# GNN kernel: ordering of the Pool engine's set-up fills, staging of gather indices in the edge passes, and the transposes and score-buffer ordering in the attention pass

A Trainium2 kernel in raw Bass, reviewed for correctness before it was run.

## The reference

~~~python
import numpy as np
import jax
import jax.numpy as jnp
def _softmax(x, axis=-1):
    return jax.nn.softmax(x, axis=axis)
def _gelu(x):
    return jax.nn.gelu(x, approximate=True)
def _silu(x):
    return jax.nn.silu(x)
def _sigmoid(x):
    return jax.nn.sigmoid(x)
def _layernorm(x, axis=-1, eps=1e-05):
    m = jnp.mean(x, axis=axis, keepdims=True)
    v = jnp.var(x, axis=axis, keepdims=True)
    return (x - m) / jnp.sqrt(v + eps)
def _scatter_add(tgt, idx, src, axis=0):
    return tgt.at[idx].add(src)
def _segment_sum(src, seg, n):
    return jax.ops.segment_sum(src, seg, n)
kernel_name = 'mk_gnn_resnorm_d4_gnn_r32_a03d55'
def setup_inputs(seed: int=0):
    np.random.seed(seed)
    _w = jnp.asarray
    def _rec_inputs():
        import jax
        import jax.numpy as jnp
        _gk = jax.random.key(seed)
        x = -0.000202 + 1 * jax.random.normal(jax.random.fold_in(_gk, 1), (3125, 64), jnp.float32)
        _s = jax.random.randint(jax.random.fold_in(_gk, 2), (50000,), 0, 3125, jnp.int32)
        _d = jax.random.randint(jax.random.fold_in(_gk, 3), (50000,), 0, 3125, jnp.int32)
        _loop = jnp.arange(3125, dtype=jnp.int32)
        src = jnp.concatenate([_s, _d, _loop])
        dst = jnp.concatenate([_d, _s, _loop])
        _o = jnp.argsort(dst, stable=True)
        src = src[_o]
        dst = dst[_o]
        edge_attr_64 = 7.68618e-05 + 1.00005 * jax.random.normal(jax.random.fold_in(_gk, 13), (103125, 64), jnp.float32)
        edge_weight = jax.random.uniform(jax.random.fold_in(_gk, 15), (103125,), jnp.float32, 0.0, 1)
        return (x, src, dst, edge_attr_64, edge_weight)
    x, src, dst, edge_attr_64, edge_weight = _rec_inputs()
    def _L0_gnn_setup():
        import jax, jax.numpy as jnp
        import numpy as np
        N_NODES = 3125
        N_EDGES = 31250
        D_IN = 64
        D_OUT = 64
        key = jax.random.key(seed)
        k_x, k_ei, k_ea, k_w, k_b = jax.random.split(key, 5)
        x = jax.random.normal(k_x, (N_NODES, D_IN), dtype=jnp.float32)
        edge_index = jax.random.randint(k_ei, (2, N_EDGES), 0, N_NODES, dtype=jnp.int64)
        edge_attr = jax.random.normal(k_ea, (N_EDGES, D_IN), dtype=jnp.float32)
        bound = 1.0 / np.sqrt(D_IN)
        W = jax.random.uniform(k_w, (D_OUT, D_IN), dtype=jnp.float32, minval=-bound, maxval=bound)
        b = jax.random.uniform(k_b, (D_OUT,), dtype=jnp.float32, minval=-bound, maxval=bound)
        eps = jnp.zeros((), dtype=jnp.float32)
        return {'x': x, 'edge_index': edge_index, 'edge_attr': edge_attr, 'W': W, 'b': b, 'eps': eps}
    _L0_gnn_all = _L0_gnn_setup()
    _L0_gnn_in = {k: v for k, v in _L0_gnn_all.items() if k in ('W', 'b', 'eps')}
    del _L0_gnn_all
    def _L1_gnn_setup():
        import jax, jax.numpy as jnp
        import numpy as np
        import math
        N_NODES = 3125
        D = 64
        N_EDGES = 40000
        LN_EPS = 1e-05
        key = jax.random.key(seed)
        ks = jax.random.split(key, 8)
        x = jax.random.normal(ks[0], (N_NODES, D), dtype=jnp.float32)
        edge_index = jax.random.randint(ks[1], (2, N_EDGES), 0, N_NODES, dtype=jnp.int64)
        limit = 0.1 * math.sqrt(6.0 / (D + D))
        qk_w = jax.random.uniform(ks[2], (D, D), dtype=jnp.float32, minval=-limit, maxval=limit)
        v_w = jax.random.uniform(ks[3], (D, D), dtype=jnp.float32, minval=-limit, maxval=limit)
        o_w = jax.random.uniform(ks[4], (D, D), dtype=jnp.float32, minval=-limit, maxval=limit)
        qk_b = jnp.zeros((D,), dtype=jnp.float32)
        v_b = jnp.zeros((D,), dtype=jnp.float32)
        o_b = jnp.zeros((D,), dtype=jnp.float32)
        ln_g = jnp.ones((D,), dtype=jnp.float32)
        ln_b = jnp.zeros((D,), dtype=jnp.float32)
        return {'x': x, 'edge_index': edge_index, 'qk_w': qk_w, 'qk_b': qk_b, 'v_w': v_w, 'v_b': v_b, 'o_w': o_w, 'o_b': o_b, 'ln_g': ln_g, 'ln_b': ln_b}
    _L1_gnn_all = _L1_gnn_setup()
    _L1_gnn_in = {k: v for k, v in _L1_gnn_all.items() if k in ('qk_w', 'qk_b', 'v_w', 'v_b', 'o_w', 'o_b', 'ln_g', 'ln_b')}
    del _L1_gnn_all
    def _L2_gnn_setup():
        import jax, jax.numpy as jnp
        import numpy as np
        N_NODES = 3125
        N_EDGES = 50000
        DIM = 64
        LAYERS = 2
        key = jax.random.key(seed)
        k1, k2, k3, k4 = jax.random.split(key, 4)
        h = jax.random.normal(k1, (N_NODES, DIM), dtype=jnp.float32)
        w = jax.random.uniform(k2, (N_EDGES,), dtype=jnp.float32)
        src = jax.random.randint(k3, (N_EDGES,), 0, N_NODES, dtype=jnp.int32)
        dst = jax.random.randint(k4, (N_EDGES,), 0, N_NODES, dtype=jnp.int32)
        return {'h': h, 'w': w, 'src': src, 'dst': dst}
    _L2_gnn_all = _L2_gnn_setup()
    _L2_gnn_in = {k: v for k, v in _L2_gnn_all.items() if k in ()}
    del _L2_gnn_all
    def _L3_gnn_setup():
        import jax, jax.numpy as jnp
        import numpy as np
        N = 2048
        E = 32768
        DIN = 64
        DOUT = 64
        def _linear(x, W, b):
            return x @ W.T + b
        def _mean_agg(h, norm, src, dst, n_nodes):
            msg = (h * norm)[src]
            summed = jax.ops.segment_sum(msg, dst, num_segments=n_nodes)
            deg = jax.ops.segment_sum(jnp.ones((dst.shape[0],), h.dtype), dst, num_segments=n_nodes)
            return summed / jnp.maximum(deg, 1.0)[:, None]
        key = jax.random.key(seed)
        ks = jax.random.split(key, 16)
        inp = {'feat': jax.random.normal(ks[0], (N, DIN), dtype=jnp.float32), 'norm': jax.random.uniform(ks[1], (N, 1), dtype=jnp.float32), 'src': jax.random.randint(ks[2], (E,), 0, N, dtype=jnp.int32), 'dst': jax.random.randint(ks[3], (E,), 0, N, dtype=jnp.int32)}
        s = 0.05
        inp['W_self'] = jax.random.normal(ks[4], (DOUT, DIN)) * s
        inp['b_self'] = jnp.zeros((DOUT,), jnp.float32)
        inp['W_self_high'] = jax.random.normal(ks[5], (DOUT, DIN)) * s
        inp['b_self_high'] = jnp.zeros((DOUT,), jnp.float32)
        inp['W_neigh'] = jax.random.normal(ks[6], (DOUT, DIN)) * s
        inp['b_neigh'] = jnp.zeros((DOUT,), jnp.float32)
        inp['W_neigh_high'] = jax.random.normal(ks[7], (DOUT, DIN)) * s
        inp['b_neigh_high'] = jnp.zeros((DOUT,), jnp.float32)
        inp['W_id'] = jax.random.normal(ks[8], (DOUT, DIN)) * s
        inp['b_id'] = jnp.zeros((DOUT,), jnp.float32)
        inp['w_att_low'] = jax.random.normal(ks[9], (1, DOUT)) * s
        inp['w_att_high'] = jax.random.normal(ks[10], (1, DOUT)) * s
        inp['w_att_mlp'] = jax.random.normal(ks[11], (1, DOUT)) * s
        inp['W_att'] = jax.random.normal(ks[12], (3, 3)) * s
        return inp
    _L3_gnn_all = _L3_gnn_setup()
    _L3_gnn_in = {k: v for k, v in _L3_gnn_all.items() if k in ('W_self', 'b_self', 'W_self_high', 'b_self_high', 'W_neigh', 'b_neigh', 'W_neigh_high', 'b_neigh_high', 'W_id', 'b_id', 'w_att_low', 'w_att_high', 'w_att_mlp', 'W_att')}
    del _L3_gnn_all
    return {'x': x, 'src': src, 'dst': dst, 'edge_attr_64': edge_attr_64, 'edge_weight': edge_weight, 'L0_gnn_W': _L0_gnn_in['W'], 'L0_gnn_b': _L0_gnn_in['b'], 'L0_gnn_eps': _L0_gnn_in['eps'], 'L1_gnn_qk_w': _L1_gnn_in['qk_w'], 'L1_gnn_qk_b': _L1_gnn_in['qk_b'], 'L1_gnn_v_w': _L1_gnn_in['v_w'], 'L1_gnn_v_b': _L1_gnn_in['v_b'], 'L1_gnn_o_w': _L1_gnn_in['o_w'], 'L1_gnn_o_b': _L1_gnn_in['o_b'], 'L1_gnn_ln_g': _L1_gnn_in['ln_g'], 'L1_gnn_ln_b': _L1_gnn_in['ln_b'], 'L3_gnn_W_self': _L3_gnn_in['W_self'], 'L3_gnn_b_self': _L3_gnn_in['b_self'], 'L3_gnn_W_self_high': _L3_gnn_in['W_self_high'], 'L3_gnn_b_self_high': _L3_gnn_in['b_self_high'], 'L3_gnn_W_neigh': _L3_gnn_in['W_neigh'], 'L3_gnn_b_neigh': _L3_gnn_in['b_neigh'], 'L3_gnn_W_neigh_high': _L3_gnn_in['W_neigh_high'], 'L3_gnn_b_neigh_high': _L3_gnn_in['b_neigh_high'], 'L3_gnn_W_id': _L3_gnn_in['W_id'], 'L3_gnn_b_id': _L3_gnn_in['b_id'], 'L3_gnn_w_att_low': _L3_gnn_in['w_att_low'], 'L3_gnn_w_att_high': _L3_gnn_in['w_att_high'], 'L3_gnn_w_att_mlp': _L3_gnn_in['w_att_mlp'], 'L3_gnn_W_att': _L3_gnn_in['W_att']}
def reference(x, src, dst, edge_attr_64, edge_weight, L0_gnn_W, L0_gnn_b, L0_gnn_eps, L1_gnn_qk_w, L1_gnn_qk_b, L1_gnn_v_w, L1_gnn_v_b, L1_gnn_o_w, L1_gnn_o_b, L1_gnn_ln_g, L1_gnn_ln_b, L3_gnn_W_self, L3_gnn_b_self, L3_gnn_W_self_high, L3_gnn_b_self_high, L3_gnn_W_neigh, L3_gnn_b_neigh, L3_gnn_W_neigh_high, L3_gnn_b_neigh_high, L3_gnn_W_id, L3_gnn_b_id, L3_gnn_w_att_low, L3_gnn_w_att_high, L3_gnn_w_att_mlp, L3_gnn_W_att):
    import jax
    import jax.numpy as jnp
    def _L0_gnn_ref(x, edge_index, edge_attr, W, b, eps):
        import jax, jax.numpy as jnp
        import numpy as np
        N_NODES = 3125
        N_EDGES = 31250
        D_IN = 64
        D_OUT = 64
        src = edge_index[0]
        dst = edge_index[1]
        msg = jax.nn.relu(x[src] + edge_attr)
        agg = jax.ops.segment_sum(msg, dst, num_segments=x.shape[0])
        h = (1.0 + eps) * x + agg
        out = h @ W.T + b
        return jax.nn.relu(out)
    def _L1_gnn_ref(x, edge_index, qk_w, qk_b, v_w, v_b, o_w, o_b, ln_g, ln_b):
        import jax, jax.numpy as jnp
        import numpy as np
        import math
        N_NODES = 3125
        D = 64
        N_EDGES = 40000
        LN_EPS = 1e-05
        n = x.shape[0]
        qk = x @ qk_w.T + qk_b
        v = x @ v_w.T + v_b
        src = edge_index[0]
        dst = edge_index[1]
        scores = jnp.sum(qk[dst] * qk[src], axis=-1) / math.sqrt(v.shape[-1])
        scores = jnp.clip(scores, -5.0, 5.0)
        seg_max = jax.ops.segment_max(scores, dst, num_segments=n)
        e = jnp.exp(scores - seg_max[dst])
        seg_sum = jax.ops.segment_sum(e, dst, num_segments=n)
        attn = e / seg_sum[dst]
        out = jax.ops.segment_sum(attn[:, None] * v[src], dst, num_segments=n)
        out = out @ o_w.T + o_b
        h = out + x
        mu = jnp.mean(h, axis=-1, keepdims=True)
        var = jnp.mean(jnp.square(h - mu), axis=-1, keepdims=True)
        h = (h - mu) * jax.lax.rsqrt(var + LN_EPS)
        return h * ln_g + ln_b
    def _L2_gnn_ref(h, w, src, dst):
        import jax, jax.numpy as jnp
        import numpy as np
        N_NODES = 3125
        N_EDGES = 50000
        DIM = 64
        LAYERS = 2
        N = h.shape[0]
        deg = jnp.maximum(jax.ops.segment_sum(w, dst, num_segments=N), 1.0)
        norm = deg[:, None] ** (-0.5)
        embs = [h]
        for _ in range(LAYERS):
            h_norm = h * norm
            m = h_norm[src] * w[:, None]
            neigh_sum = jax.ops.segment_sum(m, dst, num_segments=N)
            h = neigh_sum * norm
            embs.append(h)
        return jnp.mean(jnp.stack(embs, axis=1), axis=1)
    def _L3_gnn_ref(feat, norm, src, dst, W_self, b_self, W_self_high, b_self_high, W_neigh, b_neigh, W_neigh_high, b_neigh_high, W_id, b_id, w_att_low, w_att_high, w_att_mlp, W_att):
        import jax, jax.numpy as jnp
        import numpy as np
        N = 2048
        E = 32768
        DIN = 64
        DOUT = 64
        def _linear(x, W, b):
            return x @ W.T + b
        def _mean_agg(h, norm, src, dst, n_nodes):
            msg = (h * norm)[src]
            summed = jax.ops.segment_sum(msg, dst, num_segments=n_nodes)
            deg = jax.ops.segment_sum(jnp.ones((dst.shape[0],), h.dtype), dst, num_segments=n_nodes)
            return summed / jnp.maximum(deg, 1.0)[:, None]
        n = feat.shape[0]
        self_low = jax.nn.relu(_linear(feat, W_self, b_self))
        self_high = jax.nn.relu(_linear(feat, W_self_high, b_self_high))
        neigh_low = _mean_agg(jax.nn.relu(_linear(feat, W_neigh, b_neigh)), norm, src, dst, n)
        neigh_high = _mean_agg(jax.nn.relu(_linear(feat, W_neigh_high, b_neigh_high)), norm, src, dst, n)
        low = self_low + neigh_low
        high = self_high - neigh_high
        identity = jax.nn.relu(_linear(feat, W_id, b_id))
        logits = jnp.concatenate([low @ w_att_low.T, high @ w_att_high.T, identity @ w_att_mlp.T], axis=1)
        att = jax.nn.softmax(jax.nn.sigmoid(logits) @ W_att.T / 3.0, axis=1)
        rst = 3.0 * (att[:, 0:1] * low + att[:, 1:2] * high + att[:, 2:3] * identity)
        return rst
    edge_index = jnp.stack([src, dst])
    deg = jnp.maximum(jax.ops.segment_sum(jnp.ones(dst.shape, jnp.float32), dst, num_segments=3125), 1.0)
    deg_isqrt = deg ** (-0.5)
    x = _layernorm(x + _L0_gnn_ref(x, edge_index, edge_attr_64, L0_gnn_W, L0_gnn_b, L0_gnn_eps), axis=-1)
    x = _layernorm(x + _L1_gnn_ref(x, edge_index, L1_gnn_qk_w, L1_gnn_qk_b, L1_gnn_v_w, L1_gnn_v_b, L1_gnn_o_w, L1_gnn_o_b, L1_gnn_ln_g, L1_gnn_ln_b), axis=-1)
    x = _layernorm(x + _L2_gnn_ref(x, edge_weight, src, dst), axis=-1)
    x = _layernorm(x + _L3_gnn_ref(x, deg_isqrt[:, None], src, dst, L3_gnn_W_self, L3_gnn_b_self, L3_gnn_W_self_high, L3_gnn_b_self_high, L3_gnn_W_neigh, L3_gnn_b_neigh, L3_gnn_W_neigh_high, L3_gnn_b_neigh_high, L3_gnn_W_id, L3_gnn_b_id, L3_gnn_w_att_low, L3_gnn_w_att_high, L3_gnn_w_att_mlp, L3_gnn_W_att), axis=-1)
    return x
_drawn_inputs = setup_inputs
def setup_inputs(seed=0):
    import zlib
    import numpy as np
    out = dict(_drawn_inputs(seed))
    spreads = {'L1_gnn_qk_b': (0.0, 2.0),
     'L1_gnn_v_b': (0.0, 0.8),
     'L1_gnn_o_b': (0.0, 0.1),
     'L1_gnn_ln_g': (1.0, 0.2),
     'L1_gnn_ln_b': (0.0, 0.1),
     'L3_gnn_b_self': (0.0, 0.1),
     'L3_gnn_b_self_high': (0.0, 0.1),
     'L3_gnn_b_neigh': (0.0, 0.638),
     'L3_gnn_b_neigh_high': (0.0, 0.631),
     'L3_gnn_b_id': (0.0, 0.1)}
    factors = {'edge_weight': 42.453,
     'L0_gnn_b': 6.469,
     'L1_gnn_qk_w': 8.0,
     'L1_gnn_v_w': 8.0,
     'L1_gnn_o_w': 5.806,
     'L3_gnn_w_att_low': 64.0,
     'L3_gnn_w_att_high': 64.0,
     'L3_gnn_w_att_mlp': 64.0,
     'L3_gnn_W_att': 64.0}
    for name, (base, spread) in spreads.items():
        noise = np.random.default_rng([zlib.crc32(name.encode()), seed]).standard_normal(out[name].shape)
        drawn = base * np.exp(spread * noise) if base else spread * noise
        out[name] = jnp.asarray(drawn.astype(out[name].dtype))
    for name, factor in factors.items():
        out[name] = (out[name] * factor).astype(out[name].dtype)
    return out
~~~

## The kernel before

This version failed with a data race:

~~~text
RaceCondition: Serialization hazard (Pool instruction with Q7 core 0 writing SBUF partitions 64-79 then Pool instruction with Q7 core 4 writing SBUF partitions 64-79): the earlier instruction is Pool instruction #12 and engine Pool is only synchronized with Pool instructions through #9 when the current instruction issues; two Q7 cores both reading, or both writing, the same 16 SBUF partitions at the same time can corrupt data and hang the Pool engine (seen on trn2 hardware). Make the Pool engine wait for the earlier instruction's completion before it issues the current one.
Earlier instruction:
I-109 :  PL Memset out=[dt.float32@h_t_set+204800:[[3200, 1], [1, 3200]]] mode=Const constant=1065353216  update:S[made]++1
Current instruction:
I-110 :  PL Memset out=[dt.float32@msg_set:[[2112, 128], [1, 2112]]] mode=Const constant=1065353216  update:S[made]++1
~~~

Parts that the change does not touch are left out, as marked.

~~~python
from contextlib import ExitStack
import concourse.bass as bass
from concourse import mybir
P = 128
D = 64
NODES = 3125
EDGES = 103125
CHUNKS = -(-NODES // P)
NPAD = CHUNKS * P
LAST_NODES = NODES - (CHUNKS - 1) * P
FULL_TILES = EDGES // P
TILES = -(-EDGES // P)
TAIL_EDGES = EDGES - FULL_TILES * P
G = 8
GROUPS = -(-TILES // G)
LAST_TILES = TILES - (GROUPS - 1) * G
U = 4
ROUNDS = (GROUPS - 1) // U
TBLK = -(-TILES // P)
LAST_BLK_TILES = FULL_TILES - (TBLK - 1) * P
TCOLS = TBLK * P
AGG = NPAD + P
BANK = 512
PER_BANK = BANK // P
assert GROUPS == ROUNDS * U + 1 and TCOLS >= (GROUPS + 2) * G
F32 = mybir.dt.float32
I32 = mybir.dt.int32
ALU = mybir.AluOpType
ACT = mybir.ActivationFunctionType
AX_X = mybir.AxisListType.X
DVE_ONLY = (mybir.EngineType.DVE,)
PE_ONLY = (mybir.EngineType.PE,)
LN_EPS = 1e-5
IN_RANGE = "a first destination is a node's number"
LINEAR = [("L0_gnn_W", "L0_gnn_b"), ("L1_gnn_qk_w", "L1_gnn_qk_b"), ("L1_gnn_v_w", "L1_gnn_v_b"),
          ("L3_gnn_W_neigh", "L3_gnn_b_neigh"), ("L3_gnn_W_neigh_high", "L3_gnn_b_neigh_high"),
          ("L3_gnn_W_self", "L3_gnn_b_self"), ("L3_gnn_W_self_high", "L3_gnn_b_self_high"),
          ("L3_gnn_W_id", "L3_gnn_b_id"), ("L1_gnn_o_w", None)]
W_L0, W_QK, W_V, W_NEIGH, W_SELF, W_ID, W_O = 0, 1, 2, 3, 5, 7, 8
ROWS = ["L1_gnn_o_b", "L1_gnn_ln_g", "L1_gnn_ln_b", "L3_gnn_w_att_low", "L3_gnn_w_att_high",
        "L3_gnn_w_att_mlp"]
R_OB, R_LNG, R_LNB, R_ATT = 0, 1, 2, 3
def gnn_program(nc, ins, out):
    with ExitStack() as ctx:
        def sb(name, shape, dt=F32):
            return ctx.enter_context(nc.sbuf_tensor(name, shape, dt))
        def sem(name):
            return ctx.enter_context(nc.semaphore(name))
        qkv_table = nc.dram_tensor("qkv_table", [NPAD, 2 * D], F32, kind="Internal").ap()
        h0_table = nc.dram_tensor("h0_table", [NPAD, D], F32, kind="Internal").ap()
        h1_table = nc.dram_tensor("h1_table", [NPAD, D], F32, kind="Internal").ap()
        neigh_table = nc.dram_tensor("neigh_table", [NPAD, 2 * D], F32, kind="Internal").ap()
        ident = sb("ident", [P, P])
        iota_i = sb("iota_i", [P, P], I32)
        iota = sb("iota", [P, P])
        src_idx = sb("src_idx", [P, TCOLS], I32)
        dst_rel = sb("dst_rel", [P, TCOLS])
        weight = sb("weight", [P, TCOLS])
        first_dst = sb("first_dst", [1, GROUPS * G], I32)
        w_stage = sb("w_stage", [D, len(LINEAR), D])
        w_t = sb("w_t", [D + 1, 8, D])
        o_t = sb("o_t", [D + 1, D + 1])
        rows = sb("rows", [P, len(ROWS), D])
        w_att = sb("w_att", [P, 9])
# ... lines 65 to 78 left out
        rdeg = sb("rdeg", [P, CHUNKS])
        x_t = sb("x_t", [D + 1, NPAD])
        h_t = sb("h_t", [D + 1, NPAD])
        qk_t = sb("qk_t", [D, AGG])
        agg = sb("agg", [P, AGG])
        idx = [sb(f"idx{k}", [P, G], I32) for k in range(U)]
        rows_g = sb("rows_g", [P, U, G, 2 * D + 1])
        attr = sb("attr", [P, U, G, D])
        msg = sb("msg", [P, U, G, D + 2])
        onehot = sb("onehot", [P, U, G, P])
        src_t = sb("src_t", [D, G, P])
        scores = sb("scores", [P, G, P])
        probs = sb("probs", [P, G, P])
        ps = ctx.enter_context(nc.psum_tensor("ps", [P, 8 * BANK], F32))
# ... lines 93 to 105 left out
        ld_edges, ld_w, ld_x, ld_base = sem("ld_edges"), sem("ld_w"), sem("ld_x"), sem("ld_base")
        cleared, consts, made = sem("cleared"), sem("consts"), sem("made")
        edges_f, edges_t, w_done, x_done, base0 = (sem("edges_f"), sem("edges_t"), sem("w_done"),
                                                   sem("x_done"), sem("base0"))
        stage_i = attr[:, :, :, :].rearrange("p k j d -> p (k j d)")[:, 0:2 * TCOLS].bitcast(I32).rearrange(
            "p (n b e) -> p n b e", n=2, e=P)
        stage_f = onehot[:, :, :, :].rearrange("p k j d -> p (k j d)")[:, 0:3 * TCOLS].rearrange(
            "p (n b e) -> p n b e", n=3, e=P)
        stage_w = stage_f[:, 2, :, :]
        PS_EDGE = [0, 2 * BANK, 4 * BANK]
        PS_W = 6 * BANK
        with nc.Block() as block:
            @block.sync
            def _(sp):
                sp.wait_ge(cleared, 4)
                for n, (a, stage) in enumerate(((src_d, stage_i[:, 0, :, :]), (dst_d, stage_i[:, 1, :, :]),
                                                (w_d, stage_w))):
                    full, part, tail = edge_blocks(a)
                    sp.dma_start(stage[:, 0:TBLK - 1, :], full).then_inc(ld_edges, 16)
                    sp.dma_start(stage[0:LAST_BLK_TILES, TBLK - 1, :], part).then_inc(ld_edges, 16)
                    sp.dma_start(stage[LAST_BLK_TILES:LAST_BLK_TILES + 1, TBLK - 1, 0:TAIL_EDGES],
                                 tail).then_inc(ld_edges, 16)
                for n, (w, b) in enumerate(LINEAR):
                    sp.dma_start(w_stage[:, n, :], ins[w]).then_inc(ld_w, 16)
                    if b:
                        sp.dma_start(w_t[D:D + 1, n, :], ins[b].rearrange("(a d) -> a d", a=1)).then_inc(ld_w, 16)
            @block.scalar
            def _(act):
# ... lines 134 to 136 left out
                    act.dma_start(first_dst[0:1, 0:FULL_TILES], firsts).then_inc(ld_base, 16)
                act.dma_start(first_dst[0:1, FULL_TILES:FULL_TILES + 1],
                              dst_d[FULL_TILES * P:FULL_TILES * P + 1].rearrange("(a e) -> a e", a=1)
                              ).then_inc(ld_base, 16)
                full, last = node_rows(ins["x"])
                act.wait_ge(cleared, 5)
                act.dma_start(x[:, 0:CHUNKS - 1, :], full).then_inc(ld_x, 16)
                act.dma_start(x[0:LAST_NODES, CHUNKS - 1, :], last).then_inc(ld_x, 16)
                for n, name in enumerate(ROWS):
                    act.dma_start(rows[:, n, :], ins[name].partition_broadcast(P)).then_inc(ld_w, 16)
                act.dma_start(w_att[:, :], ins["L3_gnn_W_att"].partition_broadcast(P)).then_inc(ld_w, 16)
                act.dma_start(eps0[:, :], ins["L0_gnn_eps"].partition_broadcast(P)).then_inc(ld_w, 16)
                act.wait_ge(ld_x, 32)
                act.wait_ge(ld_base, 32)
            LD_W = 16 * (2 * len(LINEAR) - 1 + len(ROWS) + 2)
            @block.gpsimd
            def _(pool):
                pool.memset(ident[:, :], 0.0).then_inc(consts, 1)
                pool.iota(iota_i[:, :], pattern=[[1, P]], base=0, channel_multiplier=0).then_inc(consts, 1)
                pool.wait_ge(consts, 2)
                pool.affine_select(out=ident[:, :], in_=ident[:, :], compare_op=ALU.not_equal, fill=1.0,
                                   base=0, pattern=[[-1, P]], channel_multiplier=1).then_inc(made, 1)
                pool.memset(o_t[:, :], 0.0).then_inc(consts, 1)
                pool.wait_ge(consts, 3)
                pool.memset(o_t[D:D + 1, D:D + 1], 1.0).then_inc(made, 1)
                pool.memset(x_t[D:D + 1, :], 1.0).then_inc(made, 1)
                pool.memset(h_t[D:D + 1, :], 1.0).then_inc(made, 1)
                pool.memset(msg[:, :, :, :], 1.0).then_inc(made, 1)
                pool.memset(rows_g[:, :, :, :], 1.0).then_inc(made, 1)
                pool.memset(qk_t[:, NPAD:AGG], 0.0).then_inc(made, 1)
                pool.wait_ge(made, 7)
            @block.vector
            def _(dve):
                dve.memset(stage_i[:, :, TBLK - 1, :], -1).then_inc(cleared, 1)
                dve.memset(stage_w[:, TBLK - 1, :], 0.0).then_inc(cleared, 1)
                dve.memset(first_dst[:, :], 0).then_inc(base0, 1)
                dve.memset(agg[:, :], 0.0).then_inc(cleared, 1)
                dve.memset(w_t[:, :, :], 0.0).then_inc(cleared, 1)
                dve.memset(x[:, CHUNKS - 1, :], 0.0).then_inc(cleared, 1)
                dve.wait_ge(ld_edges, 9 * 16)
                dve.tensor_scalar(stage_f[:, 0, :, :], stage_i[:, 0, :, :], 0.0, None, ALU.max).then_inc(edges_f, 1)
                dve.tensor_copy(stage_f[:, 1, :, :], stage_i[:, 1, :, :]).then_inc(edges_f, 1)
                dve.wait_ge(edges_f, 2)
                for b in range(TBLK):
                    dve.tensor_copy(stat[:, 0, b:b + 1], stage_f[:, 1, b, 0:1]).then_inc(edges_f, 1)
                dve.wait_ge(edges_f, 2 + TBLK)
                for b in range(TBLK):
                    dve.tensor_scalar(stage_f[:, 1, b, :], stage_f[:, 1, b, :], stat[:, 0, b:b + 1], None,
                                      ALU.subtract).then_inc(edges_f, 1)
                dve.wait_ge(consts, 2)
                dve.tensor_copy(iota[:, :], iota_i[:, :]).then_inc(edges_f, 1)
                for n, to in enumerate((src_idx, dst_rel, weight)):
                    dve.wait_ge(edges_t, n + 1)
                    dve.tensor_copy(to[:, :], ps[:, PS_EDGE[n]:PS_EDGE[n] + TCOLS]).then_inc(edges_f, 1)
                dve.wait_ge(w_done, 1)
                dve.wait_ge(made, 2)
                dve.tensor_copy(w_t[0:D, :, :], ps[0:D, PS_W:PS_W + 8 * D].rearrange("p (n d) -> p n d", d=D)
                                ).then_inc(edges_f, 1)
                dve.tensor_copy(o_t[0:D, 0:D], ps[0:D, PS_W + BANK:PS_W + BANK + D]).then_inc(edges_f, 1)
                dve.tensor_scalar(eps0_p1[:, :], eps0[:, :], 1.0, None, ALU.add).then_inc(edges_f, 1)
                dve.wait_ge(edges_f, 2 + 2 * TBLK + 1 + 3 + 3)
            @block.tensor
            def _(pe):
                pe.wait_ge(made, 1)
                pe.wait_ge(edges_f, 2 + 2 * TBLK)
                for n in range(3):
                    for b in range(TBLK):
                        t = pe.transpose(ps[:, PS_EDGE[n] + b * P:PS_EDGE[n] + (b + 1) * P],
                                         stage_f[:, n, b, :], ident[:, :])
                    t.then_inc(edges_t, 1)
                pe.wait_ge(ld_w, LD_W)
                for n in range(len(LINEAR)):
                    t = pe.transpose(ps[0:D, PS_W + n * D:PS_W + (n + 1) * D], w_stage[:, n, :],
                                     ident[0:D, 0:D])
                t.then_inc(w_done, 1)
        def transpose_nodes(name):
            t_done, t_copied = sem(f"{name}_t_done"), sem(f"{name}_t_copied")
            banks = -(-CHUNKS // PER_BANK)
            with nc.Block() as block:
                @block.tensor
                def _(pe):
                    for c in range(CHUNKS):
                        t = pe.transpose(ps[0:D, c * P:(c + 1) * P], x[:, c, :], ident[:, :])
                        if c % PER_BANK == PER_BANK - 1 or c == CHUNKS - 1:
                            t.then_inc(t_done, 1)
                @block.scalar
                def _(act):
                    for b in range(banks):
                        end = min((b + 1) * BANK, NPAD)
                        act.wait_ge(t_done, b + 1)
                        nc.scalar.copy(x_t[0:D, b * BANK:end], ps[0:D, b * BANK:end]).then_inc(t_copied, 1)
                    act.wait_ge(t_copied, banks)
        def edge_pass(name, source, width, with_attr=False, weighted=False):
            gathered = [sem(f"{name}_gathered{k}") for k in range(U)]
            attr_in = [sem(f"{name}_attr_in{k}") for k in range(U)]
            tail_in = sem(f"{name}_tail_in")
            staged, mm_done, onehot_in, hot, agg_free, added = (
                sem(f"{name}_staged"), sem(f"{name}_mm_done"), sem(f"{name}_onehot_in"), sem(f"{name}_hot"),
                sem(f"{name}_agg_free"), sem(f"{name}_added"))
            summed, msg_in, relu_in = sem(f"{name}_summed"), sem(f"{name}_msg_in"), sem(f"{name}_relu_in")
            out_rows = D + 2 if with_attr else width
            lhs = msg if with_attr else rows_g
            def window_sums(b):
                return ps[0:out_rows, (b % 2) * G * P:(b % 2 + 1) * G * P]
            with nc.Block() as block:
                @block.gpsimd
                def _(pool):
                    def stage(g, k):
                        pool.tensor_copy(idx[k][:, :], src_idx[:, bass.ds(g * G, G)]).then_inc(staged, 1)
                    def gather(g, k):
                        pool.wait_ge(staged, g + 1)
                        for j in range(G):
                            pool.indirect_dma_start(rows_g[:, k, j, 0:width], None, source,
                                                    bass.IndirectOffsetOnAxis(ap=idx[k][:, j:j + 1], axis=0)
                                                    ).then_inc(gathered[k], 16)
                    stage(0, 0)
                    stage(1, 1)
                    with pool.Fori(0, ROUNDS) as r:
                        for k in range(U):
                            g = r * U + k
                            pool.wait_ge(mm_done, g + 1)
                            stage(g + 2, (k + 2) % U)
                            gather(g, k)
                    pool.wait_ge(mm_done, GROUPS)
                    gather(GROUPS - 1, 0)
                if with_attr:
                    @block.sync
                    def _(sp):
                        by_tile = ins["edge_attr_64"][0:FULL_TILES * P, :].rearrange("(t p) d -> p t d", p=P)
                        with sp.Fori(0, ROUNDS) as r:
                            for k in range(U):
                                g = r * U + k
                                sp.wait_ge(msg_in, g + 1)
                                sp.dma_start(attr[:, k, :, :], by_tile[:, bass.ds(g * G, G), :]
                                             ).then_inc(attr_in[k], 16)
                        sp.wait_ge(msg_in, GROUPS)
                        sp.dma_start(attr[0:TAIL_EDGES, 0, LAST_TILES - 1, :],
                                     ins["edge_attr_64"][FULL_TILES * P:EDGES, :]).then_inc(tail_in, 16)
                        sp.wait_ge(tail_in, 16)
                        sp.dma_start(attr[:, 0, 0:LAST_TILES - 1, :], by_tile[:, (GROUPS - 1) * G:FULL_TILES, :]
                                     ).then_inc(attr_in[0], 16)
                    @block.scalar
                    def _(act):
                        act.sem_inc(msg_in, U)
                        def relu_group(g, k):
                            act.wait_ge(summed, g + 1)
                            act.wait_ge(mm_done, g + 1)
                            nc.scalar.activation(msg[:, k, :, 0:D], attr[:, k, :, :], ACT.Relu).then_inc(relu_in, 1)
                            act.wait_ge(relu_in, g + 1)
                            nc.scalar.copy(msg[:, k, :, D + 1:D + 2],
                                           weight[:, bass.ds(g * G, G)].unsqueeze(2)).then_inc(msg_in, 1)
                        with act.Fori(0, ROUNDS) as r:
                            for k in range(U):
                                relu_group(r * U + k, k)
                        relu_group(GROUPS - 1, 0)
                @block.tensor
                def _(pe):
                    pe.sem_inc(mm_done, 3)
                    def products(g, k, r, tiles):
                        if with_attr:
                            pe.wait_ge(msg_in, g + 1 + U)
                        else:
                            pe.wait_ge(gathered[k], (r + 1) * 16 * G)
                        pe.wait_ge(onehot_in, g + 1)
# ... lines 301 to 304 left out
                        mm.then_inc(mm_done, 1)
                    with pe.Fori(0, ROUNDS) as r:
                        for k in range(U):
                            products(r * U + k, k, r, G)
                    products(GROUPS - 1, 0, ROUNDS, LAST_TILES)
                @block.vector
                def _(dve):
                    dve.sem_inc(agg_free, 2)
                    def prepare(g, k, r):
                        if with_attr:
                            dve.wait_ge(gathered[k], (r + 1) * 16 * G)
                            dve.wait_ge(attr_in[k], (r + 1) * 16)
                            dve.tensor_tensor(attr[:, k, :, :], attr[:, k, :, :], rows_g[:, k, :, 0:D],
                                              ALU.add).then_inc(summed, 1)
                        dve.wait_ge(mm_done, g + 1)
# ... lines 320 to 323 left out
                        if weighted:
                            eq.then_inc(hot, 1)
                            dve.wait_ge(hot, g + 1)
                            dve.tensor_tensor(hot_k, hot_k,
                                              weight[:, bass.ds(g * G, G)].unsqueeze(2).broadcast_to([P, G, P]),
                                              ALU.mult).then_inc(onehot_in, 1)
                        else:
                            eq.then_inc(onehot_in, 1)
                    def accumulate(g, k, tiles):
# ... lines 333 to 342 left out
                        add.then_inc(agg_free, 1)
                        dve.wait_ge(agg_free, g + 3)
                    prepare(0, 0, 0)
                    with dve.Fori(0, ROUNDS) as r:
                        for k in range(U):
                            g = r * U + k
                            k1 = (k + 1) % U
                            prepare(g + 1, k1, r + (k + 1) // U)
                            accumulate(g, k, G)
                    accumulate(GROUPS - 1, 0, LAST_TILES)
        def attention_pass(name, source):
            gathered = [sem(f"{name}_gathered{k}") for k in range(U)]
            staged, mm_done, hot, agg_free, added = (
                sem(f"{name}_staged"), sem(f"{name}_mm_done"), sem(f"{name}_hot"),
                sem(f"{name}_agg_free"), sem(f"{name}_added"))
            t_done, src_t_in, s_done, clipped, exped, probs_in = (
                sem(f"{name}_t_done"), sem(f"{name}_src_t_in"), sem(f"{name}_s_done"), sem(f"{name}_clipped"),
                sem(f"{name}_exped"), sem(f"{name}_probs_in"))
            ps_t = ps[0:D, 0:G * P]
            ps_s = ps[:, G * P:2 * G * P]
            ps_o = ps[0:D + 1, 2 * G * P:3 * G * P]
            with nc.Block() as block:
                @block.gpsimd
                def _(pool):
                    def stage(g, k):
                        pool.tensor_copy(idx[k][:, :], src_idx[:, bass.ds(g * G, G)]).then_inc(staged, 1)
                    def gather(g, k):
                        pool.wait_ge(staged, g + 1)
                        for j in range(G):
                            pool.indirect_dma_start(rows_g[:, k, j, 0:2 * D], None, source,
                                                    bass.IndirectOffsetOnAxis(ap=idx[k][:, j:j + 1], axis=0)
                                                    ).then_inc(gathered[k], 16)
                    stage(0, 0)
                    stage(1, 1)
                    with pool.Fori(0, ROUNDS) as r:
                        for k in range(U):
                            g = r * U + k
                            pool.wait_ge(mm_done, g + 1)
                            stage(g + 2, (k + 2) % U)
                            gather(g, k)
                    pool.wait_ge(mm_done, GROUPS)
                    gather(GROUPS - 1, 0)
                @block.tensor
                def _(pe):
                    pe.sem_inc(mm_done, 3)
                    def turn(g, k, r):
                        pe.wait_ge(gathered[k], (r + 1) * 16 * G)
                        pe.wait_ge(src_t_in, g + 1)
                        for j in range(G):
                            t = pe.transpose(ps_t[:, j * P:(j + 1) * P], rows_g[:, k, j, 0:D], ident[:, :])
                        t.then_inc(t_done, 1)
                    def score(g):
                        _, bases = nc.values_load_multi_w_load_instructions(
                            first_dst[0:1, bass.ds(g * G, G)], engines=PE_ONLY, min_val=0,
                            max_val=NODES - 1, skip_runtime_bounds_check_because=IN_RANGE)
                        pe.wait_ge(src_t_in, g + 2)
                        pe.wait_ge(clipped, g + 1)
                        for j in range(G):
                            mm = pe.matmul(ps_s[:, j * P:(j + 1) * P], lhsT=src_t[:, j, :],
                                           rhs=qk_t[:, bass.ds(bases[j], P)], start=True, stop=True)
                        mm.then_inc(s_done, 1)
                    def products(g, k, tiles):
                        pe.wait_ge(probs_in, g + 1)
                        pe.wait_ge(agg_free, g + 1)
                        for j in range(tiles):
                            mm = pe.matmul(ps_o[:, j * P:(j + 1) * P], lhsT=rows_g[:, k, j, D:2 * D + 1],
                                           rhs=probs[:, j, :], start=True, stop=True)
                        mm.then_inc(mm_done, 1)
                    turn(0, 0, 0)
                    score(0)
                    with pe.Fori(0, ROUNDS) as r:
                        for k in range(U):
                            g = r * U + k
                            turn(g + 1, (k + 1) % U, r + (k + 1) // U)
                            score(g + 1)
                            products(g, k, G)
                    products(GROUPS - 1, 0, LAST_TILES)
                @block.scalar
                def _(act):
                    act.sem_inc(src_t_in, 1)
                    def group(g):
                        act.wait_ge(t_done, g + 1)
                        act.wait_ge(s_done, g + 1)
                        nc.scalar.copy(src_t[:, :, :], ps_t.rearrange("p (j e) -> p j e", e=P)).then_inc(src_t_in, 1)
                        act.wait_ge(clipped, g + 2)
                        act.wait_ge(probs_in, g)  if not isinstance(g, int) or g > 0 else None
                        nc.scalar.activation(scores[:, :, :], scores[:, :, :], ACT.Exp, scale=1.0 / 8.0
                                             ).then_inc(exped, 1)
                    group(0)
                    with act.Fori(1, GROUPS) as g:
                        group(g)
                @block.vector
                def _(dve):
                    dve.sem_inc(agg_free, 1)
                    dve.sem_inc(clipped, 1)
                    dve.sem_inc(s_done, 1)
                    def clip(g, k):
                        dve.tensor_tensor(onehot[:, k, :, :], iota[:, :].unsqueeze(1).broadcast_to([P, G, P]),
                                          dst_rel[:, bass.ds(g * G, G)].unsqueeze(2).broadcast_to([P, G, P]),
                                          ALU.is_equal).then_inc(hot, 1)
                        dve.wait_ge(s_done, g + 2)
                        dve.tensor_scalar(scores[:, :, :], ps_s.rearrange("p (j e) -> p j e", e=P), 40.0, -40.0,
                                          ALU.min, ALU.max).then_inc(clipped, 1)
                    def pick(g, k):
                        dve.wait_ge(exped, g + 1)
                        dve.wait_ge(hot, g + 1)
                        dve.tensor_tensor(probs[:, :, :], scores[:, :, :], onehot[:, k, :, :], ALU.mult
                                          ).then_inc(probs_in, 1)
                    def accumulate(g, tiles):
                        _, bases = nc.values_load_multi_w_load_instructions(
                            first_dst[0:1, bass.ds(g * G, tiles)], engines=DVE_ONLY, min_val=0,
                            max_val=NODES - 1, skip_runtime_bounds_check_because=IN_RANGE)
                        dve.wait_ge(mm_done, g + 4)
                        for j in range(tiles):
                            window = agg[0:D + 1, bass.ds(bases[j], P)]
                            add = dve.tensor_tensor(window, window, ps_o[:, j * P:(j + 1) * P], ALU.add)
                            if j < tiles - 1:
                                add.then_inc(added, 1)
                                dve.wait_ge(added, g * (G - 1) + (j + 1))
                        add.then_inc(agg_free, 1)
                        dve.wait_ge(agg_free, g + 2)
                    clip(0, 0)
                    pick(0, 0)
                    with dve.Fori(0, ROUNDS) as r:
                        for k in range(U):
                            g = r * U + k
                            clip(g + 1, (k + 1) % U)
                            accumulate(g, G)
                            pick(g + 1, (k + 1) % U)
                    accumulate(GROUPS - 1, LAST_TILES)
        def layer_norm(dve, link, into, of, sqrt_in, sqrt_out, n, eps=LN_EPS):
            mean, var, rstd = stat[:, 1, :], stat[:, 2, :], stat[:, 3, :]
            link(dve.tensor_reduce(mean, of[:, :, :], AX_X, ALU.add))
            link(dve.tensor_scalar(mean, mean, 1.0 / D, None, ALU.mult))
            link(dve.tensor_tensor(of[:, :, :], of[:, :, :], over_features(mean), ALU.subtract))
            link(dve.tensor_tensor(y3[:, :, :], of[:, :, :], of[:, :, :], ALU.mult))
            link(dve.tensor_reduce(var, y3[:, :, :], AX_X, ALU.add))
            dve.tensor_scalar(var, var, 1.0 / D, eps, ALU.mult, ALU.add).then_inc(sqrt_in, 1)
            dve.wait_ge(sqrt_out, n + 1)
            link(dve.reciprocal(rstd, stat[:, 4, :]))
            link(dve.tensor_tensor(into[:, :, :], of[:, :, :], over_features(rstd), ALU.mult))
        def take_roots(act, sqrt_in, sqrt_out, count):
            for n in range(count):
                act.wait_ge(sqrt_in, n + 1)
                nc.scalar.activation(stat[:, 4, :], stat[:, 2, :], ACT.Sqrt).then_inc(sqrt_out, 1)
# ... lines 488 to 498 left out
        PS_DEG = 4 * BANK
        with nc.Block() as block:
            @block.vector
            def _(dve):
                link = chained(dve, "n0")
                dve.scalar_tensor_tensor(h_t[0:D, :], x_t[0:D, :], eps0_p1[0:D, 0:1], agg[0:D, 0:NPAD],
                                         ALU.mult, ALU.add).then_inc(h_in, 1)
                dve.wait_ge(mm0, 1)
                link(dve.tensor_copy(degs[:, :, :],
                                     ps[:, PS_DEG:PS_DEG + 2 * CHUNKS].rearrange("p (c k) -> p c k", k=2)))
                edges_n, weights_n = stat[:, 5, :], stat[:, 6, :]
                link(dve.tensor_scalar(edges_n, degs[:, :, 0], 1.0, None, ALU.max))
                dve.tensor_scalar(weights_n, degs[:, :, 1], 1.0, None, ALU.max).then_inc(deg_in, 1)
                link(dve.reciprocal(rdeg[:, :], edges_n))
                dve.wait_ge(deg_out, 2)
                link(dve.reciprocal(norm3[:, :], stat[:, 7, :]))
                link(dve.reciprocal(norm2[:, :], stat[:, 8, :]))
                dve.wait_ge(mm0, 2)
                link(dve.tensor_scalar(y[:, :, :], ps[:, 0:CHUNKS * D].rearrange("p (c d) -> p c d", d=D), 0.0,
                                       None, ALU.max))
                link(dve.tensor_tensor(y[:, :, :], y[:, :, :], x[:, :, :], ALU.add))
                layer_norm(dve, link, x, y, sq_in, sq_out, 0)
# ... lines 521 to 528 left out
            def _(pe):
                for c in range(CHUNKS):
                    t = pe.transpose(ps[:, PS_DEG + 2 * c:PS_DEG + 2 * c + 2], agg[D:D + 2, c * P:(c + 1) * P],
                                     ident[D:D + 2, D:D + 2])
                t.then_inc(mm0, 1)
                pe.wait_ge(h_in, 1)
                for c in range(CHUNKS):
                    t = pe.matmul(ps[:, c * D:(c + 1) * D], lhsT=h_t[:, c * P:(c + 1) * P], rhs=w_t[:, W_L0, :],
                                  start=True, stop=True)
                t.then_inc(mm0, 1)
        def to_table(name, slot, relu_norm, dram):
            lin, lin_in, written = sem(f"{name}_lin"), sem(f"{name}_lin_in"), sem(f"{name}_written")
            banks = -(-CHUNKS // PER_BANK)
            with nc.Block() as block:
                @block.tensor
                def _(pe):
                    for c in range(CHUNKS):
                        t = pe.matmul(ps[:, c * P:(c + 1) * P], lhsT=x_t[:, c * P:(c + 1) * P],
                                      rhs=w_t[:, slot:slot + 2, :], start=True, stop=True)
                        if c % PER_BANK == PER_BANK - 1 or c == CHUNKS - 1:
                            t.then_inc(lin, 1)
                @block.vector
                def _(dve):
                    link = chained(dve, name)
                    for b in range(banks):
                        c0, c1 = b * PER_BANK, min((b + 1) * PER_BANK, CHUNKS)
                        view = ps[:, c0 * P:c1 * P].rearrange("p (c d) -> p c d", d=P)
                        dve.wait_ge(lin, b + 1)
                        if relu_norm:
                            link(dve.tensor_scalar(table[:, c0:c1, :], view, 0.0, None, ALU.max))
                            dve.tensor_tensor(table[:, c0:c1, :], table[:, c0:c1, :],
                                              norm3[:, c0:c1].unsqueeze(2).broadcast_to([P, c1 - c0, P]),
                                              ALU.mult).then_inc(lin_in, 1)
                        else:
                            dve.tensor_copy(table[:, c0:c1, :], view).then_inc(lin_in, 1)
                @block.sync
                def _(sp):
# ... lines 566 to 571 left out
        with nc.Block() as block:
            @block.tensor
            def _(pe):
                for b in range(-(-NPAD // BANK)):
                    end = min((b + 1) * BANK, NPAD)
                    pe.matmul(ps[0:D, b * BANK:end], lhsT=w_t[:, W_QK, :], rhs=x_t[:, b * BANK:end],
                              start=True, stop=True).then_inc(qt_done, 1)
            @block.scalar
            def _(act):
                for b in range(-(-NPAD // BANK)):
                    end = min((b + 1) * BANK, NPAD)
                    act.wait_ge(qt_done, b + 1)
                    nc.scalar.copy(qk_t[:, b * BANK:end], ps[0:D, b * BANK:end]).then_inc(qt_in, 1)
                act.wait_ge(qt_in, -(-NPAD // BANK))
        attention_pass("p1", qkv_table)
        mm1, sq1_in, sq1_out, num_in, h0_in, h0_written = (sem("mm1"), sem("n1_sq_in"), sem("n1_sq_out"),
                                                           sem("num_in"), sem("h0_in"), sem("h0_written"))
        with nc.Block() as block:
            @block.tensor
            def _(pe):
                for c in range(CHUNKS):
                    t = pe.matmul(ps[:, c * P:c * P + D + 1], lhsT=agg[0:D + 1, c * P:(c + 1) * P], rhs=o_t[:, :],
                                  start=True, stop=True)
                t.then_inc(mm1, 1)
            @block.vector
            def _(dve):
                link = chained(dve, "n1")
                view = ps[:, 0:NPAD].rearrange("p (c d) -> p c d", d=P)
                den = stat[:, 5, :]
                dve.wait_ge(mm1, 1)
                link(dve.tensor_scalar(den, view[:, :, D], 1e-3, None, ALU.max))
                link(dve.reciprocal(den, den))
                link(dve.tensor_tensor(y[:, :, :], view[:, :, 0:D], over_features(den), ALU.mult))
                link(dve.tensor_tensor(y[:, :, :], y[:, :, :], over_chunks(rows[:, R_OB, :]), ALU.add))
                link(dve.tensor_tensor(y[:, :, :], y[:, :, :], x[:, :, :], ALU.add))
# ... lines 607 to 746 left out
_INS = (["x", "src", "dst", "edge_attr_64", "edge_weight", "L0_gnn_eps", "L3_gnn_W_att"] + ROWS
        + [w for w, _ in LINEAR] + [b for _, b in LINEAR if b])
_FLAT = set(ROWS) | {"L0_gnn_eps", "L3_gnn_W_att"}
def kernel(**inputs):
# ... lines 751 to 756 left out
    for name in _INS:
# ... lines 758 to 761 left out
        args[name] = nc.dram_tensor(f"in_{name}", a.shape, _mybir.dt.from_np(a.dtype), kind="ExternalInput").ap()
    out = nc.dram_tensor("out_0", (NODES, D), _mybir.dt.float32, kind="ExternalOutput").ap()
# ... lines 764 to 767 left out
~~~

## The change

The change makes the Pool engine wait for each set-up fill before it issues the next, so that no two Q7 cores write the same partitions at once. Gather indices are now staged one group ahead instead of two, so an index slot is refilled only after the group that last used it has been multiplied. In the attention pass each gathered tile is transposed as a full 128 by 128 block and only the first 64 rows are copied out. The reuse of the score buffer is now ordered by the Vector engine itself, which waits for the previous masking product before it clips the next scores.

~~~diff
--- before.py
+++ after.py
@@ -21,9 +21,9 @@
 TCOLS = TBLK * P
 AGG = NPAD + P
 BANK = 512
 PER_BANK = BANK // P
-assert GROUPS == ROUNDS * U + 1 and TCOLS >= (GROUPS + 2) * G
+assert GROUPS == ROUNDS * U + 1 and TCOLS >= (GROUPS + 1) * G
 F32 = mybir.dt.float32
 I32 = mybir.dt.int32
 ALU = mybir.AluOpType
 ACT = mybir.ActivationFunctionType
@@ -151,21 +151,21 @@
             LD_W = 16 * (2 * len(LINEAR) - 1 + len(ROWS) + 2)
             @block.gpsimd
             def _(pool):
                 pool.memset(ident[:, :], 0.0).then_inc(consts, 1)
+                pool.wait_ge(consts, 1)
                 pool.iota(iota_i[:, :], pattern=[[1, P]], base=0, channel_multiplier=0).then_inc(consts, 1)
                 pool.wait_ge(consts, 2)
                 pool.affine_select(out=ident[:, :], in_=ident[:, :], compare_op=ALU.not_equal, fill=1.0,
                                    base=0, pattern=[[-1, P]], channel_multiplier=1).then_inc(made, 1)
+                pool.wait_ge(made, 1)
                 pool.memset(o_t[:, :], 0.0).then_inc(consts, 1)
                 pool.wait_ge(consts, 3)
-                pool.memset(o_t[D:D + 1, D:D + 1], 1.0).then_inc(made, 1)
-                pool.memset(x_t[D:D + 1, :], 1.0).then_inc(made, 1)
-                pool.memset(h_t[D:D + 1, :], 1.0).then_inc(made, 1)
-                pool.memset(msg[:, :, :, :], 1.0).then_inc(made, 1)
-                pool.memset(rows_g[:, :, :, :], 1.0).then_inc(made, 1)
-                pool.memset(qk_t[:, NPAD:AGG], 0.0).then_inc(made, 1)
-                pool.wait_ge(made, 7)
+                for n, (view, value) in enumerate(((o_t[D:D + 1, D:D + 1], 1.0), (x_t[D:D + 1, :], 1.0),
+                                                   (h_t[D:D + 1, :], 1.0), (msg[:, :, :, :], 1.0),
+                                                   (rows_g[:, :, :, :], 1.0), (qk_t[:, NPAD:AGG], 0.0))):
+                    pool.memset(view, value).then_inc(made, 1)
+                    pool.wait_ge(made, n + 2)
             @block.vector
             def _(dve):
                 dve.memset(stage_i[:, :, TBLK - 1, :], -1).then_inc(cleared, 1)
                 dve.memset(stage_w[:, TBLK - 1, :], 0.0).then_inc(cleared, 1)
@@ -243,22 +243,22 @@
                 def _(pool):
                     def stage(g, k):
                         pool.tensor_copy(idx[k][:, :], src_idx[:, bass.ds(g * G, G)]).then_inc(staged, 1)
                     def gather(g, k):
-                        pool.wait_ge(staged, g + 1)
                         for j in range(G):
                             pool.indirect_dma_start(rows_g[:, k, j, 0:width], None, source,
                                                     bass.IndirectOffsetOnAxis(ap=idx[k][:, j:j + 1], axis=0)
                                                     ).then_inc(gathered[k], 16)
                     stage(0, 0)
-                    stage(1, 1)
                     with pool.Fori(0, ROUNDS) as r:
                         for k in range(U):
                             g = r * U + k
                             pool.wait_ge(mm_done, g + 1)
-                            stage(g + 2, (k + 2) % U)
+                            pool.wait_ge(staged, g + 1)
+                            stage(g + 1, (k + 1) % U)
                             gather(g, k)
                     pool.wait_ge(mm_done, GROUPS)
+                    pool.wait_ge(staged, GROUPS)
                     gather(GROUPS - 1, 0)
                 if with_attr:
                     @block.sync
                     def _(sp):
@@ -357,40 +357,40 @@
                 sem(f"{name}_agg_free"), sem(f"{name}_added"))
             t_done, src_t_in, s_done, clipped, exped, probs_in = (
                 sem(f"{name}_t_done"), sem(f"{name}_src_t_in"), sem(f"{name}_s_done"), sem(f"{name}_clipped"),
                 sem(f"{name}_exped"), sem(f"{name}_probs_in"))
-            ps_t = ps[0:D, 0:G * P]
+            ps_t = ps[:, 0:G * P]
             ps_s = ps[:, G * P:2 * G * P]
             ps_o = ps[0:D + 1, 2 * G * P:3 * G * P]
             with nc.Block() as block:
                 @block.gpsimd
                 def _(pool):
                     def stage(g, k):
                         pool.tensor_copy(idx[k][:, :], src_idx[:, bass.ds(g * G, G)]).then_inc(staged, 1)
                     def gather(g, k):
-                        pool.wait_ge(staged, g + 1)
                         for j in range(G):
                             pool.indirect_dma_start(rows_g[:, k, j, 0:2 * D], None, source,
                                                     bass.IndirectOffsetOnAxis(ap=idx[k][:, j:j + 1], axis=0)
                                                     ).then_inc(gathered[k], 16)
                     stage(0, 0)
-                    stage(1, 1)
                     with pool.Fori(0, ROUNDS) as r:
                         for k in range(U):
                             g = r * U + k
                             pool.wait_ge(mm_done, g + 1)
-                            stage(g + 2, (k + 2) % U)
+                            pool.wait_ge(staged, g + 1)
+                            stage(g + 1, (k + 1) % U)
                             gather(g, k)
                     pool.wait_ge(mm_done, GROUPS)
+                    pool.wait_ge(staged, GROUPS)
                     gather(GROUPS - 1, 0)
                 @block.tensor
                 def _(pe):
                     pe.sem_inc(mm_done, 3)
                     def turn(g, k, r):
                         pe.wait_ge(gathered[k], (r + 1) * 16 * G)
                         pe.wait_ge(src_t_in, g + 1)
                         for j in range(G):
-                            t = pe.transpose(ps_t[:, j * P:(j + 1) * P], rows_g[:, k, j, 0:D], ident[:, :])
+                            t = pe.transpose(ps_t[:, j * P:(j + 1) * P], rows_g[:, k, j, 0:P], ident[:, :])
                         t.then_inc(t_done, 1)
                     def score(g):
                         _, bases = nc.values_load_multi_w_load_instructions(
                             first_dst[0:1, bass.ds(g * G, G)], engines=PE_ONLY, min_val=0,
@@ -422,11 +422,10 @@
                     act.sem_inc(src_t_in, 1)
                     def group(g):
                         act.wait_ge(t_done, g + 1)
                         act.wait_ge(s_done, g + 1)
-                        nc.scalar.copy(src_t[:, :, :], ps_t.rearrange("p (j e) -> p j e", e=P)).then_inc(src_t_in, 1)
+                        nc.scalar.copy(src_t[:, :, :], ps_t[0:D, :].rearrange("p (j e) -> p j e", e=P)).then_inc(src_t_in, 1)
                         act.wait_ge(clipped, g + 2)
-                        act.wait_ge(probs_in, g)  if not isinstance(g, int) or g > 0 else None
                         nc.scalar.activation(scores[:, :, :], scores[:, :, :], ACT.Exp, scale=1.0 / 8.0
                                              ).then_inc(exped, 1)
                     group(0)
                     with act.Fori(1, GROUPS) as g:
@@ -465,8 +464,9 @@
                     pick(0, 0)
                     with dve.Fori(0, ROUNDS) as r:
                         for k in range(U):
                             g = r * U + k
+                            dve.wait_ge(probs_in, g + 1)
                             clip(g + 1, (k + 1) % U)
                             accumulate(g, G)
                             pick(g + 1, (k + 1) % U)
                     accumulate(GROUPS - 1, LAST_TILES)
~~~

## The check

The check is the build for the chip, then a run in the instruction-level simulator with its race detector on. The run must end, and the outputs must be finite and agree with the reference within bounds. The ways it can end:

A. it passes
B. a data race: two accesses to the same memory (SBUF, PSUM or DRAM) that nothing orders, a PSUM bank conflict among them
C. a semaphore race: a wait that different increments can meet, or an increment or clear that is not ordered with a wait and can change what the wait sees
D. deadlock or hang: instructions wait on each other for ever, whether the build finds the cycle, the simulator stops, or the run times out
E. NaN or inf turns up in an output or on the way
F. wrong values: finite, but they differ from the reference by more than the check allows
G. a read of memory that was never written or still holds another tile's data, or an access out of bounds
H. the build refuses the kernel: no space, an operand or instruction that the hardware rules do not allow, or a check of the builder such as low-precision accumulation
I. the chip stops the program with an error

## The review, before the run

Constants: 806 tiles, `GROUPS` 101, `ROUNDS` 25, `LAST_TILES` 6, `TCOLS` 896.

**Set-up fills on Pool.** `consts` goes 1, 2, 3 and `made` goes 1 to 7. The loop has six fills and waits `made >= n + 2`, which is 2 to 7. Every fill has completed before the next issues, so the pair in the error (`h_t[D:D+1]` by core 0, `msg` by core 4) is ordered. PE's `made >= 1` still means the identity. DVE's `made >= 2` still follows the `o_t` clear, because Pool waits `consts >= 3` first.

**Index slots.** `stage(g + 1, (k + 1) % U)` overwrites the slot of group g-3. Pool has waited `mm_done >= g + 1`. With 3 added up front, that means products(g-3) are done.
- In the plain and attention passes PE waited for those gathers itself.
- With `with_attr` the chain is DVE `gathered`, `summed`, ACT `msg_in`, PE `mm_done`.
- The old two-ahead staging touched group g-2, which this wait did not cover.
- `staged` gets 101 increments, and the last wait is `GROUPS`, 101.
- The highest index column read is 808, below 896.
- Gather(g) reads `idx[k]` after `staged >= g + 1`, and the staging in flight writes another tensor.

**`rows_g`.** Gather(g) overwrites group g-4, and the wait covers products(g-3). Each `gathered[k]` wait is for the full 8 × 16 per visit. The next visit's DMAs are issued only after that wait has passed.

**Attention, PSUM.** The three regions are banks 0-1, 2-3 and 4-5.
- `ps_t` is protected by `src_t_in >= g + 1` before the next turn.
- `ps_s` is protected by `clipped >= g + 1`.
- `ps_o` is protected by `agg_free >= g + 1`.
- The wider transpose stays in banks 0-1. Columns 0 to 127 of `rows_g` are exactly the gathered `2 * D`, so no unwritten byte is read.
- ACT's slice `ps_t[0:D, :]` matches `src_t`.

**Attention, `scores` and `probs`.**
- Removing ACT's `probs_in` wait is sound. Exp(g) waits `clipped >= g + 2`, and clip(g) now follows `dve.wait_ge(probs_in, g + 1)` of the previous trip, so pick(g-1) has finished reading.
- Pick(g-1) waited for exp(g-1), so the two writers of `scores` are ordered.
- `probs` is rewritten only after accumulate(g) saw `mm_done >= g + 4`, which is products(g).

**`s_done`.** DVE and PE both increment it. ACT's first wait for 1 can be met only by DVE, because score(0) needs `src_t_in >= 2`, which follows that wait. Later values need every earlier increment.

**Deadlock.** In trip g, PE's turn(g+1) needs gather(g+1), which needs products(g-2), already done. Score(g+1) needs ACT's copy(g+1), which follows exp(g) and clip(g). DVE waits for pick(g) before clip(g+1). No cycle appears. The last gather needs products(97), done two trips before turn(100).

**Edge pass tail.** `msg_in >= 101` with 4 preloaded means msg(96), so slot 0 of `attr` is free. `attr_in[0]` reaches 26 × 16. Stale rows are finite and their one-hot rows are zero. Padding tiles 806 and 807 would match column 0, but the last products and accumulates take only 6 tiles.

**Numerics.** Clipping at ±40 and then scaling by 1/8 equals clipping at ±5. Every node has a self loop, so the denominator exceeds the 1e-3 floor. `qk_t` spans 3328 columns, and the largest window ends at 3252.

**Least trust.** `stage(g + 1, ...)` is still running when `gather(g, k)` issues. If the detector counts the index reads of descriptor generation as Q7 reads, the two could clash over partitions. The copy covers all 128 partitions from 0, with each core on its own 16 as the Trainium skill's "GPSIMD Engine Reference" describes, and the data are separate. That suspicion is weak, though no line closes it fully. The earlier run stopped in the first block, so everything later, including the parts not shown, runs on this form for the first time.

Chances: A 0.58, B 0.18, C 0.04, D 0.05, E 0.02, F 0.06, G 0.03, H 0.03, I 0.01.

Forecast: A

## The result

The version passed the check.

## Why

**The failing pair.** The earlier run stopped at the fill of `h_t[D:D + 1, :]` followed by the fill of `msg`. The message gives the first to Q7 core 0 and the second to core 4, both on partitions 64-79. So a one-row fill that starts at partition 64 is done by core 0, while in a full-height fill those partitions fall to core 4. The old block had no wait between the six fills, and `pool.wait_ge(made, 7)` came only after the last of them. Now each of the six fills is followed by `pool.wait_ge(made, n + 2)`, which gives 2 to 7. The identity's `affine_select` has already given `made` its first count, so each wait means that the fill just issued is complete. With `n + 1` each wait would be met one fill too early, and the reported pair would be open again (not run).

**Index slots.** There are 101 groups and four slots. `stage(g + 1, (k + 1) % U)` rewrites the slot of group g-3. `pool.wait_ge(mm_done, g + 1)`, with 3 added by `pe.sem_inc(mm_done, 3)`, means that products 0 to g-3 are done. PE, or DVE in the pass with attributes, waited for those gathers at their full count, so nothing still reads that slot.
- The old `stage(g + 2, (k + 2) % U)` rewrote the slot of group g-2, which this wait does not cover. The earlier run did not reach it.
- A preload of 4 would cover only g-4: enough for `rows_g`, too little for the index slot (not run).
- `pool.wait_ge(staged, g + 1)` before the next `stage` keeps one staging copy in flight. `staged` ends at 101, which `pool.wait_ge(staged, GROUPS)` asks for.

**The score buffer.** Exp(g) no longer waits for `probs_in`; it waits `clipped >= g + 2`, which is clip(g). In trip g, `dve.wait_ge(probs_in, g + 1)` stands before `clip(g + 1, ...)`, so pick(g) has finished reading `scores` before they are rewritten. Exp(g+1) follows that clip, so it is ordered too. Waiting for `g` there would leave pick(g) and clip(g+1) on one engine with no wait between them that covers pick(g) (not run). The wait does not close a cycle: pick(g) stands earlier in DVE's order, and its own waits ask for exp(g) and its one-hot, neither of which needs clip(g+1).

**The wider transpose.** `rows_g[:, k, j, 0:P]` reads 128 columns, exactly the `2 * D` that the gather writes. The output fills banks 0-1 on all partitions; scores use banks 2-3 and sums banks 4-5. Each `turn(g, ...)` waits `src_t_in >= g + 1`, so ACT has copied group g-1's `ps_t[0:D, :]` out before PE writes those banks again.

**Numbers.** Every node has a self loop and edges are sorted by destination, so a 128-edge tile spans at most 128 nodes and fits its window. No window can end past 3124 + 128 = 3252, inside `AGG` = 3328. The last group's `products` and `accumulate` take 6 tiles, which keeps out tiles 806 and 807, whose padding would match column 0.

**Not settled.** The earlier run stopped in the set-up block, so it says nothing about the old staging, the old transpose or the old `probs_in` wait. One pass does not show which of these edits was needed, nor which of the new set-up waits beyond the reported pair. For the lines left out, only the pass itself speaks.

## On a chip

No chip run is shown. The Trainium skill's page "ScalarE: Activation LUTs" measures table errors of up to 165 ULP for Exp and 58 for Sqrt in [1,2), and whether the simulator models them is not shown, so the margin on a chip is open. The tool message says that the Pool hazard was seen on trn2 hardware, and this pass shows only that the detector no longer finds it.

## The review in hindsight

The forecast was right. The deciding step was to count each ring against its preload: "With 3 added up front, that means products(g-3) are done", set against the slot that `stage(g + 1, (k + 1) % U)` rewrites. The same care closed the removed ACT wait, by finding the new `dve.wait_ge(probs_in, g + 1)` that replaces it.

The place named for least trust, staging in flight beside `gather(g, k)`, raised no report. That fits the reasons given there: the copy starts from 0, with each core on its own 16, and the data are separate.

One slip and one omission. "The highest index column read is 808" should say 807, since the last slice is 800 to 807; the bound of 896 holds either way. The argument about cores, "each core on its own 16", is right for the index copy, which starts "from 0". The tool message, though, shows core 0 writing partition 64 in the `h_t` fill, so cores appear to be counted from an operand's first partition. That would explain why `h_t` and `msg` clashed, and it deserved a line.

## What to carry to other kernels

When a prefetch distance changes, take the number of the group being staged, subtract the ring length, and check that the wait minus its preload covers that group. When a wait is removed from one engine, find the line on another engine that now gives the same order, and compare its value trip by trip.
